# Pair sums and linear responses formed feature-major with wide matmuls, turned to sample-major in one shared PSUM bank, and the Scalar, Vector and Tensor engines' schedules rearranged around it

A Trainium2 kernel in raw Bass, reviewed for correctness before it was run.

## The reference

~~~python
import numpy as np
import jax
import jax.numpy as jnp
def _softmax(x, axis=-1):
    return jax.nn.softmax(x, axis=axis)
def _gelu(x):
    return jax.nn.gelu(x, approximate=True)
def _silu(x):
    return jax.nn.silu(x)
def _sigmoid(x):
    return jax.nn.sigmoid(x)
def _layernorm(x, axis=-1, eps=1e-05):
    m = jnp.mean(x, axis=axis, keepdims=True)
    v = jnp.var(x, axis=axis, keepdims=True)
    return (x - m) / jnp.sqrt(v + eps)
def _scatter_add(tgt, idx, src, axis=0):
    return tgt.at[idx].add(src)
def _segment_sum(src, seg, n):
    return jax.ops.segment_sum(src, seg, n)
kernel_name = 'mk_dlrm_tower_d1_rec_r8_be876a'
def setup_inputs(seed: int=0):
    np.random.seed(seed)
    _w = jnp.asarray
    def _rec_inputs():
        import jax
        import jax.numpy as jnp
        _tk = jax.random.key(seed)
        dense_ctx = jax.random.normal(jax.random.fold_in(_tk, 190), (2048, 16), jnp.float32)
        ids = jnp.stack([jax.random.randint(jax.random.fold_in(_tk, 200 + f), (2048,), 0, v, jnp.int32) for f, v in enumerate([1000, 1250, 1000, 12500, 1000, 1250, 1250, 12500, 1000, 12500, 12500, 12500, 1250, 1250, 12500, 1250])], axis=1)
        tbl_0 = 0.05 * jax.random.normal(jax.random.fold_in(_tk, 500 + 0), (1000, 256), jnp.float32)
        tbl_1 = 0.05 * jax.random.normal(jax.random.fold_in(_tk, 500 + 1), (1250, 256), jnp.float32)
        tbl_2 = 0.05 * jax.random.normal(jax.random.fold_in(_tk, 500 + 2), (1000, 256), jnp.float32)
        tbl_3 = 0.05 * jax.random.normal(jax.random.fold_in(_tk, 500 + 3), (12500, 256), jnp.float32)
        tbl_4 = 0.05 * jax.random.normal(jax.random.fold_in(_tk, 500 + 4), (1000, 256), jnp.float32)
        tbl_5 = 0.05 * jax.random.normal(jax.random.fold_in(_tk, 500 + 5), (1250, 256), jnp.float32)
        tbl_6 = 0.05 * jax.random.normal(jax.random.fold_in(_tk, 500 + 6), (1250, 256), jnp.float32)
        tbl_7 = 0.05 * jax.random.normal(jax.random.fold_in(_tk, 500 + 7), (12500, 256), jnp.float32)
        tbl_8 = 0.05 * jax.random.normal(jax.random.fold_in(_tk, 500 + 8), (1000, 256), jnp.float32)
        tbl_9 = 0.05 * jax.random.normal(jax.random.fold_in(_tk, 500 + 9), (12500, 256), jnp.float32)
        tbl_10 = 0.05 * jax.random.normal(jax.random.fold_in(_tk, 500 + 10), (12500, 256), jnp.float32)
        tbl_11 = 0.05 * jax.random.normal(jax.random.fold_in(_tk, 500 + 11), (12500, 256), jnp.float32)
        tbl_12 = 0.05 * jax.random.normal(jax.random.fold_in(_tk, 500 + 12), (1250, 256), jnp.float32)
        tbl_13 = 0.05 * jax.random.normal(jax.random.fold_in(_tk, 500 + 13), (1250, 256), jnp.float32)
        tbl_14 = 0.05 * jax.random.normal(jax.random.fold_in(_tk, 500 + 14), (12500, 256), jnp.float32)
        tbl_15 = 0.05 * jax.random.normal(jax.random.fold_in(_tk, 500 + 15), (1250, 256), jnp.float32)
        _rk = jax.random.fold_in(_tk, 7)
        W_top1 = 0.125 * jax.random.normal(jax.random.fold_in(_tk, 801), (64, 512), jnp.float32)
        W_top2 = 0.0441942 * jax.random.normal(jax.random.fold_in(_tk, 802), (512, 256), jnp.float32)
        W_top3 = 0.0625 * jax.random.normal(jax.random.fold_in(_tk, 803), (256, 1), jnp.float32)
        b_top1 = jnp.zeros((512,), jnp.float32)
        b_top2 = jnp.zeros((256,), jnp.float32)
        return (dense_ctx, ids, tbl_0, tbl_1, tbl_2, tbl_3, tbl_4, tbl_5, tbl_6, tbl_7, tbl_8, tbl_9, tbl_10, tbl_11, tbl_12, tbl_13, tbl_14, tbl_15, W_top1, b_top1, W_top2, b_top2, W_top3)
    dense_ctx, ids, tbl_0, tbl_1, tbl_2, tbl_3, tbl_4, tbl_5, tbl_6, tbl_7, tbl_8, tbl_9, tbl_10, tbl_11, tbl_12, tbl_13, tbl_14, tbl_15, W_top1, b_top1, W_top2, b_top2, W_top3 = _rec_inputs()
    def _L0_rec_setup():
        import jax, jax.numpy as jnp
        import numpy as np
        B, F, E = (512, 16, 256)
        N_LAYERS = 3
        key = jax.random.key(seed)
        k1, k2, k3 = jax.random.split(key, 3)
        x = jax.random.normal(k1, (B, F, E), dtype=jnp.float32)
        Ws = jax.random.normal(k2, (N_LAYERS, F, F * F), dtype=jnp.float32) * 0.05
        bs = jax.random.normal(k3, (N_LAYERS, F), dtype=jnp.float32) * 0.05
        return {'x': x, 'Ws': Ws, 'bs': bs}
    _L0_rec_all = _L0_rec_setup()
    _L0_rec_in = {k: v for k, v in _L0_rec_all.items() if k in ('Ws', 'bs')}
    del _L0_rec_all
    return {'dense_ctx': dense_ctx, 'ids': ids, 'tbl_0': tbl_0, 'tbl_1': tbl_1, 'tbl_2': tbl_2, 'tbl_3': tbl_3, 'tbl_4': tbl_4, 'tbl_5': tbl_5, 'tbl_6': tbl_6, 'tbl_7': tbl_7, 'tbl_8': tbl_8, 'tbl_9': tbl_9, 'tbl_10': tbl_10, 'tbl_11': tbl_11, 'tbl_12': tbl_12, 'tbl_13': tbl_13, 'tbl_14': tbl_14, 'tbl_15': tbl_15, 'W_top1': W_top1, 'b_top1': b_top1, 'W_top2': W_top2, 'b_top2': b_top2, 'W_top3': W_top3, 'L0_rec_Ws': _L0_rec_in['Ws'], 'L0_rec_bs': _L0_rec_in['bs']}
def reference(dense_ctx, ids, tbl_0, tbl_1, tbl_2, tbl_3, tbl_4, tbl_5, tbl_6, tbl_7, tbl_8, tbl_9, tbl_10, tbl_11, tbl_12, tbl_13, tbl_14, tbl_15, W_top1, b_top1, W_top2, b_top2, W_top3, L0_rec_Ws, L0_rec_bs):
    import jax
    import jax.numpy as jnp
    def _L0_rec_ref(x, Ws, bs):
        import jax, jax.numpy as jnp
        import numpy as np
        B, F, E = (512, 16, 256)
        N_LAYERS = 3
        B_, F_, E_ = x.shape
        n_layers = Ws.shape[0]
        xk = x
        outs = []
        for i in range(n_layers):
            z = jnp.einsum('bfe,bge->bfge', x, xk).reshape(B_, F_ * F_, E_)
            z = jnp.swapaxes(z, 1, 2)
            z = jnp.einsum('bcl,oc->bol', z, Ws[i]) + bs[i][None, :, None]
            z = jax.nn.relu(z)
            z = jnp.sum(z, axis=-1)
            outs.append(z)
            xk = jnp.broadcast_to(z[:, :, None], (B_, F_, E_))
        return jnp.concatenate(outs, axis=1)
    e = jnp.stack([tbl_0[ids[:, 0]], tbl_1[ids[:, 1]], tbl_2[ids[:, 2]], tbl_3[ids[:, 3]], tbl_4[ids[:, 4]], tbl_5[ids[:, 5]], tbl_6[ids[:, 6]], tbl_7[ids[:, 7]], tbl_8[ids[:, 8]], tbl_9[ids[:, 9]], tbl_10[ids[:, 10]], tbl_11[ids[:, 11]], tbl_12[ids[:, 12]], tbl_13[ids[:, 13]], tbl_14[ids[:, 14]], tbl_15[ids[:, 15]]], axis=1)
    z = _L0_rec_ref(e, L0_rec_Ws, L0_rec_bs)
    z = z.reshape(z.shape[0], -1)
    h = jnp.concatenate([z, dense_ctx], axis=1)
    h = jnp.maximum(h @ W_top1 + b_top1, 0.0)
    h = jnp.maximum(h @ W_top2 + b_top2, 0.0)
    y = h @ W_top3
    return y
_drawn_inputs = setup_inputs
def setup_inputs(seed=0):
    import zlib
    import numpy as np
    out = dict(_drawn_inputs(seed))
    spreads = {'b_top1': (0.0, 2.0), 'b_top2': (0.0, 2.0)}
    factors = {'dense_ctx': 8.0}
    for name, (base, spread) in spreads.items():
        noise = np.random.default_rng([zlib.crc32(name.encode()), seed]).standard_normal(out[name].shape)
        drawn = base * np.exp(spread * noise) if base else spread * noise
        out[name] = jnp.asarray(drawn.astype(out[name].dtype))
    for name, factor in factors.items():
        out[name] = (out[name] * factor).astype(out[name].dtype)
    return out
~~~

## The kernel before

This version passed the check below.

~~~python
from contextlib import ExitStack
import numpy as np
import concourse.bass as bass
from concourse import mybir
F32 = mybir.dt.float32
BF16 = mybir.dt.bfloat16
I32 = mybir.dt.int32
U32 = mybir.dt.uint32
ALU = mybir.AluOpType
ACT = mybir.ActivationFunctionType
P = 128
NF = 16
E = 256
HALVES = E // P
NL = 3
GROUPS = 4
GR = P // GROUPS
NSETS = NF // 2 + 1
SET = NF * P
DVE_SETS = 6
PROD_RING = 3
NGRP = (NSETS + 1) // 2
BANK = 512
TQ = 4
TF = NF * HALVES // TQ
PIECES = 2
PO = NF // PIECES
NTT = 2 * PIECES
NACC = 2 * NF
JUNK = 4
def build(nc, tables, ids, w0t, w12t, bias0, bias12, dense, w1, b1, w2, b2, w3,
          identity, sel_out, y_out):
    NB = ids.shape[1] // NF
    TURNS = NB // 2
    H1, H2 = w1.shape[1], w2.shape[1]
    M1, M2 = H1 // P, H2 // P
    MB = M1 + M2
    ND = dense.shape[2]
    KH = NL * NF + ND
    NQ = NB * P // BANK
    QB = BANK // P
    with ExitStack() as ctx:
        def sb(name, shape, dt=F32):
            return ctx.enter_context(nc.sbuf_tensor(name, shape, dt))
        def ps(name, shape):
            return ctx.enter_context(nc.psum_tensor(name, shape, F32))
        def sem(name):
            return ctx.enter_context(nc.semaphore(name))
        x_rows = sb("x_rows", [P, 2, NF, E])
        xt = sb("xt", [P, 2, HALVES, NF, P])
        sq = sb("sq", [P, HALVES, NF, P])
        prod = sb("prod", [P, PROD_RING, HALVES, NF, P])
        prod7 = sb("prod7", [P, HALVES, NF, P])
        prod8 = sb("prod8", [P, HALVES, NF // 2, P])
        relu0 = sb("relu0", [P, 2, 2 * BANK])
        y_sb = sb("y_sb", [P, 2, 2, NF, NF])
        outer = sb("outer", [P, PIECES, PO, NF, NF])
        junk = sb("junk", [P, JUNK, NF * NF], BF16)
        z_cur = sb("z_cur", [P, 2, NL, NF])
        z_all = sb("z_all", [P, NB, KH])
        ids_sb = sb("ids_sb", [P, NB * NF], I32)
        ids_cur = sb("ids_cur", [P, 2, NF], U32)
        w0_sb = sb("w0_sb", [P, HALVES, GR])
        w12_sb = sb("w12_sb", [P, HALVES, 2 * NF])
        bias0_sb = sb("bias0_sb", [P, 1])
        bias12_sb = sb("bias12_sb", [P, 2, NF])
        ident = sb("ident", [P, P])
        sel = sb("sel", [P, 2, NF])
        w1_sb = sb("w1_sb", [KH, H1])
        b1_sb = sb("b1_sb", [P, M1])
        w2_sb = sb("w2_sb", [P, M1, H2])
        b2_sb = sb("b2_sb", [P, M2])
        w3_sb = sb("w3_sb", [P, M2])
        y_row = sb("y_row", [1, NB * P])
        feat = prod[0:KH, 0, 0, :, :].rearrange("p f s -> p (f s)")
        h1 = x_rows[:, :, 0:M1 * BANK // E, :].rearrange("p h f e -> p h (f e)").rearrange(
            "p h (m c) -> p h m c", m=M1)
        h2 = prod7[:, :, :, :].rearrange("p h f s -> p h (f s)")[:, :, 0:M2 * BANK].rearrange(
            "p h (m c) -> p h m c", m=M2)
        z_ps = ps("z_ps", [P, 2, 2 * BANK])
        t_ps = ps("t_ps", [P, TF, P])
        z0_ps = ps("z0_ps", [P, BANK])
        y_ps = ps("y_ps", [P, NF, 2 * NF])
        setup_loaded = sem("setup_loaded")
        zeroed = sem("zeroed")
        ids_loaded = sem("ids_loaded")
        mlp_loaded = sem("mlp_loaded")
        ids_copied = sem("ids_copied")
        gathered = [sem("gathered_even"), sem("gathered_odd")]
        batches_free = sem("batches_free")
        xpose_ready = sem("xpose_ready")
        xpose_moved = sem("xpose_moved")
        dve_prod = sem("dve_prod")
        pool_prod = sem("pool_prod")
        set_done = sem("set_done")
        relu_done = sem("relu_done")
        pairs_summed = sem("pairs_summed")
        z0_moved = sem("z0_moved")
        y_ready = sem("y_ready")
        y_moved = sem("y_moved")
        outer_done = sem("outer_done")
        acc_done = sem("acc_done")
        z_stored = sem("z_stored")
        feat_ps_ready = sem("feat_ps_ready")
        feat_ready = sem("feat_ready")
        h_ready = sem("h_ready")
        h_act_done = sem("h_act_done")
        h_dve_done = sem("h_dve_done")
        out_ready = sem("out_ready")
        out_copied = sem("out_copied")
        stored = sem("stored")
        SETUP_LOADS = 5 + GROUPS
        MLP_LOADS = 6
        GATHER = 16 * NF
        block = ctx.enter_context(nc.Block())
        def done_sets(b, k):
            return NSETS * b + k + 1
        @block.sync
        def _(sp):
            sp.dma_start(ids_sb[:, :], ids).then_inc(ids_loaded, 16)
            sp.dma_start(ident[:, :], identity).then_inc(setup_loaded, 16)
            sp.dma_start(w12_sb[:, :, :], w12t.rearrange("(h p) o -> p h o", p=P)).then_inc(setup_loaded, 16)
            sp.dma_start(sel[:, :, :], sel_out).then_inc(setup_loaded, 16)
            sp.dma_start(bias12_sb[:, :, :].rearrange("p l o -> p (l o)"),
                         bias12.to_broadcast([P, 2 * NF])).then_inc(setup_loaded, 16)
            sp.wait_ge(zeroed, 2)
            sp.dma_start(w0_sb[:, :, 0:NF], w0t.rearrange("(h p) o -> p h o", p=P)).then_inc(setup_loaded, 16)
            for j in range(GROUPS):
                sp.dma_start(bias0_sb[j * GR:j * GR + NF, :], bias0).then_inc(setup_loaded, 16)
            sp.dma_start(z_all[:, :, NL * NF:KH], dense).then_inc(mlp_loaded, 16)
            sp.dma_start(w1_sb[:, :], w1).then_inc(mlp_loaded, 16)
            sp.dma_start(b1_sb[:, :], b1).then_inc(mlp_loaded, 16)
            sp.dma_start(w2_sb[:, :, :], w2.rearrange("(m p) n -> p m n", p=P)).then_inc(mlp_loaded, 16)
            sp.dma_start(b2_sb[:, :], b2).then_inc(mlp_loaded, 16)
            sp.dma_start(w3_sb[:, :], w3).then_inc(mlp_loaded, 16)
            sp.wait_ge(out_copied, NQ)
            sp.dma_start(y_out, y_row[:, :]).then_inc(stored, 16)
            sp.wait_ge(stored, 16)
        @block.gpsimd
        def _(pool):
            def gather(b, turn, par, first):
                if not first:
                    pool.wait_ge(gathered[par], GATHER * turn)
                pool.tensor_copy(ids_cur[:, par, :], ids_sb[:, bass.ds(NF * b, NF)]).then_inc(ids_copied, 1)
                if not first:
                    pool.wait_ge(xpose_ready, TQ * (b - 1))
                pool.wait_ge(ids_copied, b + 1)
                pool.sem_inc(batches_free, 1)
                for f in range(NF):
                    pool.indirect_dma_start(
                        out=x_rows[:, par, f, :], out_offset=None, in_=tables[f],
                        in_offset=bass.IndirectOffsetOnAxis(ap=ids_cur[:, par, f:f + 1], axis=0),
                    ).then_inc(gathered[par], 16)
            def products(b, par, first):
                pool.wait_ge(xpose_moved, 2 * TQ * (b + 1))
                if not first:
                    pool.wait_ge(set_done, done_sets(b - 1, 7))
                d = 7
                pool.tensor_tensor(prod7[:, :, 0:NF - d, :], xt[:, par, :, 0:NF - d, :],
                                   xt[:, par, :, d:NF, :], ALU.mult).then_inc(pool_prod, 1)
                pool.tensor_tensor(prod7[:, :, NF - d:NF, :], xt[:, par, :, NF - d:NF, :],
                                   xt[:, par, :, 0:d, :], ALU.mult).then_inc(pool_prod, 1)
                if not first:
                    pool.wait_ge(set_done, done_sets(b - 1, 8))
                d = NF // 2
                pool.tensor_tensor(prod8[:, :, :, :], xt[:, par, :, 0:d, :],
                                   xt[:, par, :, d:NF, :], ALU.mult).then_inc(pool_prod, 1)
            pool.wait_ge(ids_loaded, 16)
            gather(0, 0, 0, True)
            gather(1, 0, 1, True)
            products(0, 0, True)
            gather(2, 1, 0, False)
            products(1, 1, False)
            gather(3, 1, 1, False)
            with pool.Fori(1, TURNS - 1) as turn:
                for par in range(2):
                    products(2 * turn + par, par, False)
                    gather(2 * turn + par + 2, turn + 1, par, False)
            for par in range(2):
                products(NB - 2 + par, par, False)
        @block.scalar
        def _(act):
            act.wait_ge(setup_loaded, 16 * SETUP_LOADS)
            def move_xt(b, par, q, first):
                half, f0 = q // 2, (q % 2) * TF
                act.wait_ge(xpose_ready, TQ * b + q + 1)
                if not first and q == 0:
                    act.wait_ge(dve_prod, 2 * DVE_SETS * (b - 1))
                    act.wait_ge(pool_prod, 3 * (b - 1))
                    act.wait_ge(y_ready, b - 1)
                act.activation(xt[:, par, half, f0:f0 + TF, :], t_ps[:, :, :], ACT.Copy).then_inc(xpose_moved, 1)
                if not (isinstance(b, int) and b == 0) and q == 0:
                    act.wait_ge(set_done, done_sets(b - 1, 0))
                act.activation(sq[:, half, f0:f0 + TF, :], t_ps[:, :, :], ACT.Square).then_inc(xpose_moved, 1)
            def relu_group(b, par, g, early):
                act.wait_ge(set_done, done_sets(b, min(2 * g + 1, NSETS - 1)))
                if not early:
                    act.wait_ge(pairs_summed, NGRP * b + g - 1)
                ring = (NGRP * par + g) % 2
                n = 2 * BANK if 2 * g + 1 < NSETS else BANK // 2
                act.activation(relu0[:, ring, 0:n], z_ps[:, ring, 0:n], ACT.Relu,
                               bias=bias0_sb[:, :]).then_inc(relu_done, 1)
            def move_y(b, par, first):
                act.wait_ge(y_ready, b + 1)
                if not first:
                    act.wait_ge(outer_done, NTT * (b - 1))
                act.activation(y_sb[:, par, :, :, :].rearrange("p l o f -> p (l o) f"),
                               y_ps[:, :, :].rearrange("p f c -> p c f"), ACT.Copy).then_inc(y_moved, 1)
            def sum_piece(b, par, layer, piece, early):
                act.wait_ge(outer_done, NTT * b + PIECES * (layer - 1) + piece + 1)
                for i in range(PO):
                    o = PO * piece + i
                    if not (early and layer == 1 and o < JUNK):
                        act.wait_ge(acc_done, NACC * b + NF * (layer - 1) + o - JUNK + 1)
                    act.activation(junk[:, o % JUNK, :], outer[:, piece, i, :, :].rearrange("p f g -> p (f g)"),
                                   ACT.Relu, bias=bias12_sb[:, layer - 1, o:o + 1],
                                   accum_out=z_cur[:, par, layer, o:o + 1]).then_inc(acc_done, 1)
            def batch(b, par, first, early, last):
                late = not first
                if late:
                    relu_group(b - 1, 1 - par, NGRP - 1, False)
                move_y(b, par, early)
                if not last:
                    move_xt(b + 1, 1 - par, 0, first)
                relu_group(b, par, 0, first)
                if late:
                    sum_piece(b - 1, 1 - par, 1, 0, early)
                if not last:
                    move_xt(b + 1, 1 - par, 1, first)
                if late:
                    sum_piece(b - 1, 1 - par, 1, 1, early)
                relu_group(b, par, 1, first)
                if not last:
                    move_xt(b + 1, 1 - par, 2, first)
                if late:
                    sum_piece(b - 1, 1 - par, 2, 0, early)
                relu_group(b, par, 2, False)
                if late:
                    sum_piece(b - 1, 1 - par, 2, 1, early)
                if not last:
                    move_xt(b + 1, 1 - par, 3, first)
                relu_group(b, par, 3, False)
            for q in range(TQ):
                move_xt(0, 0, q, True)
            batch(0, 0, True, True, False)
            batch(1, 1, False, True, False)
            with act.Fori(1, TURNS - 1) as turn:
                for par in range(2):
                    batch(2 * turn + par, par, False, False, False)
            batch(NB - 2, 0, False, False, False)
            batch(NB - 1, 1, False, False, True)
            relu_group(NB - 1, 1, NGRP - 1, False)
            for layer in (1, 2):
                for piece in range(PIECES):
                    sum_piece(NB - 1, 1, layer, piece, False)
            act.wait_ge(mlp_loaded, 16 * MLP_LOADS)
            for q in range(NQ):
                for m in range(MB):
                    n = q * MB + m
                    if n % 2 == 0:
                        act.wait_ge(h_ready, n + 1)
                        bank = z_ps[:, (n % 4) // 2, (n % 2) * BANK:(n % 2 + 1) * BANK]
                        if m < M1:
                            act.activation(h1[:, q % 2, m, :], bank, ACT.Relu,
                                           bias=b1_sb[:, m:m + 1]).then_inc(h_act_done, 1)
                        else:
                            act.activation(h2[:, q % 2, m - M1, :], bank, ACT.Relu,
                                           bias=b2_sb[:, m - M1:m - M1 + 1]).then_inc(h_act_done, 1)
        @block.vector
        def _(dve):
            dve.memset(w0_sb[:, :, :], 0.0).then_inc(zeroed, 1)
            dve.memset(bias0_sb[:, :], 0.0).then_inc(zeroed, 1)
            def products(b, par, d, first):
                ring = (d - 1) % PROD_RING
                if d == 1:
                    dve.wait_ge(xpose_moved, 2 * TQ * (b + 1))
                if d > PROD_RING:
                    dve.wait_ge(set_done, done_sets(b, d - PROD_RING))
                elif not first:
                    dve.wait_ge(set_done, done_sets(b - 1, d + DVE_SETS - PROD_RING))
                dve.tensor_tensor(prod[:, ring, :, 0:NF - d, :], xt[:, par, :, 0:NF - d, :],
                                  xt[:, par, :, d:NF, :], ALU.mult).then_inc(dve_prod, 1)
                dve.tensor_tensor(prod[:, ring, :, NF - d:NF, :], xt[:, par, :, NF - d:NF, :],
                                  xt[:, par, :, 0:d, :], ALU.mult).then_inc(dve_prod, 1)
            def outer_piece(b, par, layer, piece, early):
                if layer == 1 and piece == 0:
                    dve.wait_ge(pairs_summed, NGRP * (b + 1))
                    dve.tensor_copy(z_cur[:, par, 0, :], z0_ps[:, 0:NF]).then_inc(z0_moved, 1)
                    dve.wait_ge(z0_moved, b + 1)
                    dve.wait_ge(y_moved, b + 1)
                elif layer == 2 and piece == 0:
                    dve.wait_ge(acc_done, NACC * b + NF)
                if not (early and layer == 1):
                    dve.wait_ge(acc_done, NACC * b + NF * (layer - 1) + PO * (piece - 1))
                z = z_cur[:, par, layer - 1, :]
                y = y_sb[:, par, layer - 1, piece * PO:(piece + 1) * PO, :].rearrange("p o f -> p (o f)")
                dve.tensor_tensor(outer[:, piece, :, :, :].rearrange("p o f g -> p (o f) g"),
                                  y.unsqueeze(2).to_broadcast([P, PO * NF, NF]),
                                  z.unsqueeze(1).to_broadcast([P, PO * NF, NF]), ALU.mult).then_inc(outer_done, 1)
            def keep(b, par):
                dve.wait_ge(acc_done, NACC * (b + 1))
                dve.tensor_copy(z_all[:, bass.ds(b, 1), 0:NL * NF],
                                z_cur[:, par, :, :].rearrange("p l o -> p (l o)").unsqueeze(1)
                                ).then_inc(z_stored, 1)
            def batch(b, par, first, early):
                late = not first
                products(b, par, 1, first)
                if late:
                    outer_piece(b - 1, 1 - par, 1, 0, early)
                products(b, par, 2, first)
                if late:
                    outer_piece(b - 1, 1 - par, 1, 1, early)
                products(b, par, 3, first)
                products(b, par, 4, first)
                if late:
                    outer_piece(b - 1, 1 - par, 2, 0, early)
                products(b, par, 5, first)
                if late:
                    outer_piece(b - 1, 1 - par, 2, 1, early)
                products(b, par, 6, first)
                if late:
                    keep(b - 1, 1 - par)
            batch(0, 0, True, True)
            batch(1, 1, False, True)
            with dve.Fori(1, TURNS) as turn:
                for par in range(2):
                    batch(2 * turn + par, par, False, False)
            for layer in (1, 2):
                for piece in range(PIECES):
                    outer_piece(NB - 1, 1, layer, piece, False)
            keep(NB - 1, 1)
            for q in range(NQ):
                dve.wait_ge(feat_ps_ready, q + 1)
                dve.tensor_copy(feat[:, q * BANK:(q + 1) * BANK],
                                t_ps[0:KH, (q % 2) * QB:(q % 2 + 1) * QB, :].rearrange("p b s -> p (b s)")
                                ).then_inc(feat_ready, 1)
            dve.wait_ge(mlp_loaded, 16 * MLP_LOADS)
            for q in range(NQ):
                for m in range(MB):
                    n = q * MB + m
                    if n % 2:
                        dve.wait_ge(h_ready, n + 1)
                        bank = z_ps[:, (n % 4) // 2, (n % 2) * BANK:(n % 2 + 1) * BANK]
                        dst, bia = ((h1[:, q % 2, m, :], b1_sb[:, m:m + 1]) if m < M1 else
                                    (h2[:, q % 2, m - M1, :], b2_sb[:, m - M1:m - M1 + 1]))
                        dve.tensor_scalar(dst, bank, bia, 0.0, ALU.add, ALU.max).then_inc(h_dve_done, 1)
                dve.wait_ge(out_ready, q + 1)
                dve.tensor_copy(y_row[0:1, q * BANK:(q + 1) * BANK],
                                z0_ps[0:1, :] if q % 2 else y_ps[0:1, :, :].rearrange("p f c -> p (f c)")
                                ).then_inc(out_copied, 1)
        @block.tensor
        def _(pe):
            pe.wait_ge(setup_loaded, 16 * SETUP_LOADS)
            def transposes(b, turn, par, q, first):
                half, f0 = q // 2, (q % 2) * TF
                if q == 0:
                    pe.wait_ge(gathered[par], GATHER * (turn + 1))
                if not (first and q == 0):
                    pe.wait_ge(xpose_moved, 2 * (TQ * b + q))
                for i in range(TF):
                    mm = pe.transpose(t_ps[:, i, :], x_rows[:, par, f0 + i, half * P:(half + 1) * P], ident[:, :])
                mm.then_inc(xpose_ready, 1)
            def form_y(b, par, first):
                pe.wait_ge(xpose_moved, 2 * TQ * (b + 1))
                if not first:
                    pe.wait_ge(y_moved, b)
                for f in range(NF):
                    for half in range(HALVES):
                        mm = pe.matmul(y_ps[:, f, :], xt[:, par, half, f, :], w12_sb[:, half, :],
                                       start=(half == 0), stop=(half == HALVES - 1))
                mm.then_inc(y_ready, 1)
            def contract(b, par, k, first):
                ring = (NGRP * par + k // 2) % 2
                if k % 2 == 0 and not (first and k < 4):
                    pe.wait_ge(relu_done, NGRP * b + k // 2 - 1)
                if 1 <= k <= DVE_SETS:
                    pe.wait_ge(dve_prod, 2 * DVE_SETS * b + 2 * k)
                elif k == 7:
                    pe.wait_ge(pool_prod, 3 * b + 2)
                elif k == 8:
                    pe.wait_ge(pool_prod, 3 * b + 3)
                src = (sq[:, :, :, :] if k == 0 else prod7[:, :, :, :] if k == 7 else
                       prod8[:, :, :, :] if k == 8 else prod[:, (k - 1) % PROD_RING, :, :, :])
                pairs = (NF // 2 if k == 8 else NF) // GROUPS
                col = (k % 2) * BANK
                for half in range(HALVES):
                    for j in range(GROUPS):
                        mm = pe.matmul(z_ps[j * GR:(j + 1) * GR, ring, col:col + pairs * P], w0_sb[:, half, :],
                                       src[:, half, j * pairs:(j + 1) * pairs, :],
                                       start=(half == 0), stop=(half == HALVES - 1))
                mm.then_inc(set_done, 1)
            def sum_pairs(b, par, g, first):
                ring = (NGRP * par + g) % 2
                pe.wait_ge(relu_done, NGRP * b + g + 1)
                if g == 0 and not first:
                    pe.wait_ge(z0_moved, b)
                n = 2 * BANK // P if 2 * g + 1 < NSETS else BANK // 2 // P
                for i in range(n):
                    once = g == 0 and i < BANK // P
                    mm = pe.matmul(z0_ps[:, 0:NF], relu0[:, ring, i * P:(i + 1) * P],
                                   sel[:, 0 if once else 1, :], start=(g == 0 and i == 0),
                                   stop=(g == NGRP - 1 and i == n - 1))
                mm.then_inc(pairs_summed, 1)
            def batch(b, turn, par, first, last):
                form_y(b, par, first)
                if not first:
                    sum_pairs(b - 1, 1 - par, NGRP - 1, False)
                for k in range(NSETS):
                    if k and k % 2 == 0:
                        sum_pairs(b, par, k // 2 - 1, first)
                    contract(b, par, k, first)
                    if k % 2 == 0 and k // 2 < TQ and not last:
                        transposes(b + 1, turn + par, 1 - par, k // 2, False)
            for q in range(TQ):
                transposes(0, 0, 0, q, True)
            batch(0, 0, 0, True, False)
            batch(1, 0, 1, False, False)
            with pe.Fori(1, TURNS - 1) as turn:
                for par in range(2):
                    batch(2 * turn + par, turn, par, False, False)
            batch(NB - 2, TURNS - 1, 0, False, False)
            batch(NB - 1, TURNS - 1, 1, False, True)
            sum_pairs(NB - 1, 1, NGRP - 1, False)
            pe.wait_ge(mlp_loaded, 16 * MLP_LOADS)
            pe.wait_ge(z_stored, NB)
            for q in range(NQ):
                if q >= 2:
                    pe.wait_ge(feat_ready, q - 1)
                for i in range(QB):
                    mm = pe.transpose(t_ps[0:KH, (q % 2) * QB + i, :], z_all[:, q * QB + i, :], ident[:, :])
                mm.then_inc(feat_ps_ready, 1)
            def both_done(n):
                pe.wait_ge(h_act_done, (n + 1) // 2)
                if n // 2:
                    pe.wait_ge(h_dve_done, n // 2)
            for q in range(NQ):
                pe.wait_ge(feat_ready, q + 1)
                for m in range(MB):
                    n = q * MB + m
                    if m == M1:
                        both_done(q * MB + M1)
                    elif n >= 4:
                        both_done(n - 3)
                    bank = z_ps[:, (n % 4) // 2, (n % 2) * BANK:(n % 2 + 1) * BANK]
                    if m < M1:
                        mm = pe.matmul(bank, w1_sb[:, m * P:(m + 1) * P], feat[:, q * BANK:(q + 1) * BANK],
                                       start=True, stop=True)
                    else:
                        for k in range(M1):
                            mm = pe.matmul(bank, w2_sb[:, k, (m - M1) * P:(m - M1 + 1) * P],
                                           h1[:, q % 2, k, :], start=(k == 0), stop=(k == M1 - 1))
                    mm.then_inc(h_ready, 1)
                both_done((q + 1) * MB)
                if q >= 2:
                    pe.wait_ge(out_copied, q - 1)
                for k in range(M2):
                    mm = pe.matmul(z0_ps[0:1, :] if q % 2 else y_ps[0:1, :, :].rearrange("p f c -> p (f c)"),
                                   w3_sb[:, k:k + 1], h2[:, q % 2, k, :], start=(k == 0), stop=(k == M2 - 1))
                mm.then_inc(out_ready, 1)
def kernel(**inputs):
    import concourse.bacc as bacc
    from concourse.bass_utils import run_bass_kernel_spmd as run
    a = {k: np.asarray(v) for k, v in inputs.items()}
    n = a["ids"].shape[0]
    nb = n // P
    ws = a["L0_rec_Ws"]
    bs = a["L0_rec_bs"]
    sel = np.zeros((GROUPS, GR, 2, NF), np.float32)
    for o in range(NF):
        sel[:, o, 0, o] = 1.0
        sel[:, o, 1, o] = 2.0
    arrays = {f"tbl_{f}": a[f"tbl_{f}"] for f in range(NF)}
    arrays |= {
        "ids": a["ids"].reshape(nb, P, NF).transpose(1, 0, 2).reshape(P, nb * NF),
        "w0t": ws[0].T,
        "w12t": ws[1:].reshape(2 * NF, E).T,
        "bias0": bs[0].reshape(NF, 1),
        "bias12": bs[1:].reshape(1, 2 * NF),
        "dense": a["dense_ctx"].reshape(nb, P, -1).transpose(1, 0, 2),
        "w1": a["W_top1"],
        "b1": a["b_top1"].reshape(-1, P).T,
        "w2": a["W_top2"],
        "b2": a["b_top2"].reshape(-1, P).T,
        "w3": a["W_top3"].reshape(-1, P).T,
        "identity": np.eye(P, dtype=np.float32),
        "sel_out": sel.reshape(P, 2, NF),
    }
    arrays = {k: np.ascontiguousarray(v) for k, v in arrays.items()}
    nc = bacc.Bacc("TRN2", target_bir_lowering=False, num_devices=1)
    args = [nc.dram_tensor(f"in_{k}", v.shape, mybir.dt.from_np(v.dtype), kind="ExternalInput").ap()
            for k, v in arrays.items()]
    out = nc.dram_tensor("out_y", (1, n), F32, kind="ExternalOutput").ap()
    build(nc, args[:NF], *args[NF:], out)
    r = run(nc, [{f"in_{k}": v for k, v in arrays.items()}], core_ids=[0])
    return r.results[0]["out_y"].reshape(n, 1)
~~~

## The change

The layer-0 pair sums used many 16-column matmuls, and the per-feature responses used 32 narrow matmuls. The new version streams 512 columns per matmul with the small weights stationary. It gathers pair sums in `zs_ps` by 32-partition quadrant and forms the responses transposed in `turn_ps`. Both are copied to SBUF and turned to sample-major with a few transposes or selector matmuls. The three steps that turn data share one PSUM bank, and the Scalar, Vector and Tensor queues are reordered so that those round trips hide behind the set contractions.

~~~diff
--- before.py
+++ after.py
@@ -52,8 +52,10 @@
         prod = sb("prod", [P, PROD_RING, HALVES, NF, P])
         prod7 = sb("prod7", [P, HALVES, NF, P])
         prod8 = sb("prod8", [P, HALVES, NF // 2, P])
         relu0 = sb("relu0", [P, 2, 2 * BANK])
+        zs_sb = sb("zs_sb", [P, BANK])
+        yt_sb = sb("yt_sb", [P, BANK])
         y_sb = sb("y_sb", [P, 2, 2, NF, NF])
         outer = sb("outer", [P, PIECES, PO, NF, NF])
         junk = sb("junk", [P, JUNK, NF * NF], BF16)
         z_cur = sb("z_cur", [P, 2, NL, NF])
@@ -64,9 +66,9 @@
         w12_sb = sb("w12_sb", [P, HALVES, 2 * NF])
         bias0_sb = sb("bias0_sb", [P, 1])
         bias12_sb = sb("bias12_sb", [P, 2, NF])
         ident = sb("ident", [P, P])
-        sel = sb("sel", [P, 2, NF])
+        sel = sb("sel", [P, 2, GR])
         w1_sb = sb("w1_sb", [KH, H1])
         b1_sb = sb("b1_sb", [P, M1])
         w2_sb = sb("w2_sb", [P, M1, H2])
         b2_sb = sb("b2_sb", [P, M2])
@@ -78,10 +80,10 @@
         h2 = prod7[:, :, :, :].rearrange("p h f s -> p h (f s)")[:, :, 0:M2 * BANK].rearrange(
             "p h (m c) -> p h m c", m=M2)
         z_ps = ps("z_ps", [P, 2, 2 * BANK])
         t_ps = ps("t_ps", [P, TF, P])
-        z0_ps = ps("z0_ps", [P, BANK])
-        y_ps = ps("y_ps", [P, NF, 2 * NF])
+        zs_ps = ps("zs_ps", [P, BANK])
+        turn_ps = ps("turn_ps", [P, BANK])
         setup_loaded = sem("setup_loaded")
         zeroed = sem("zeroed")
         ids_loaded = sem("ids_loaded")
         mlp_loaded = sem("mlp_loaded")
@@ -94,9 +96,13 @@
         pool_prod = sem("pool_prod")
         set_done = sem("set_done")
         relu_done = sem("relu_done")
         pairs_summed = sem("pairs_summed")
+        zs_moved = sem("zs_moved")
+        z0_ready = sem("z0_ready")
         z0_moved = sem("z0_moved")
+        yt_ready = sem("yt_ready")
+        yt_moved = sem("yt_moved")
         y_ready = sem("y_ready")
         y_moved = sem("y_moved")
         outer_done = sem("outer_done")
         acc_done = sem("acc_done")
@@ -199,14 +205,21 @@
                 ring = (NGRP * par + g) % 2
                 n = 2 * BANK if 2 * g + 1 < NSETS else BANK // 2
                 act.activation(relu0[:, ring, 0:n], z_ps[:, ring, 0:n], ACT.Relu,
                                bias=bias0_sb[:, :]).then_inc(relu_done, 1)
+            def move_zs(b):
+                act.wait_ge(pairs_summed, NGRP * (b + 1))
+                act.activation(zs_sb[:, :], zs_ps[:, :], ACT.Copy).then_inc(zs_moved, 1)
+            def move_yt(b):
+                act.wait_ge(yt_ready, b + 1)
+                act.activation(yt_sb[:, :], turn_ps[:, :], ACT.Copy).then_inc(yt_moved, 1)
             def move_y(b, par, first):
                 act.wait_ge(y_ready, b + 1)
                 if not first:
                     act.wait_ge(outer_done, NTT * (b - 1))
-                act.activation(y_sb[:, par, :, :, :].rearrange("p l o f -> p (l o) f"),
-                               y_ps[:, :, :].rearrange("p f c -> p c f"), ACT.Copy).then_inc(y_moved, 1)
+                act.activation(y_sb[:, par, :, :, :].rearrange("p l o (j i) -> p (l o) j i", j=GROUPS),
+                               turn_ps[:, :].rearrange("p (i j c) -> p c j i", i=NF // GROUPS, j=GROUPS),
+                               ACT.Copy).then_inc(y_moved, 1)
             def sum_piece(b, par, layer, piece, early):
                 act.wait_ge(outer_done, NTT * b + PIECES * (layer - 1) + piece + 1)
                 for i in range(PO):
                     o = PO * piece + i
@@ -217,30 +230,32 @@
                                    accum_out=z_cur[:, par, layer, o:o + 1]).then_inc(acc_done, 1)
             def batch(b, par, first, early, last):
                 late = not first
                 if late:
-                    relu_group(b - 1, 1 - par, NGRP - 1, False)
-                move_y(b, par, early)
+                    move_zs(b - 1)
                 if not last:
                     move_xt(b + 1, 1 - par, 0, first)
                 relu_group(b, par, 0, first)
                 if late:
                     sum_piece(b - 1, 1 - par, 1, 0, early)
                 if not last:
                     move_xt(b + 1, 1 - par, 1, first)
+                relu_group(b, par, 1, first)
                 if late:
                     sum_piece(b - 1, 1 - par, 1, 1, early)
-                relu_group(b, par, 1, first)
+                move_yt(b)
                 if not last:
                     move_xt(b + 1, 1 - par, 2, first)
+                move_y(b, par, early)
+                relu_group(b, par, 2, False)
                 if late:
                     sum_piece(b - 1, 1 - par, 2, 0, early)
-                relu_group(b, par, 2, False)
-                if late:
-                    sum_piece(b - 1, 1 - par, 2, 1, early)
                 if not last:
                     move_xt(b + 1, 1 - par, 3, first)
                 relu_group(b, par, 3, False)
+                relu_group(b, par, 4, False)
+                if late:
+                    sum_piece(b - 1, 1 - par, 2, 1, early)
             for q in range(TQ):
                 move_xt(0, 0, q, True)
             batch(0, 0, True, True, False)
             batch(1, 1, False, True, False)
@@ -248,9 +263,9 @@
                 for par in range(2):
                     batch(2 * turn + par, par, False, False, False)
             batch(NB - 2, 0, False, False, False)
             batch(NB - 1, 1, False, False, True)
-            relu_group(NB - 1, 1, NGRP - 1, False)
+            move_zs(NB - 1)
             for layer in (1, 2):
                 for piece in range(PIECES):
                     sum_piece(NB - 1, 1, layer, piece, False)
             act.wait_ge(mlp_loaded, 16 * MLP_LOADS)
@@ -283,10 +298,10 @@
                 dve.tensor_tensor(prod[:, ring, :, NF - d:NF, :], xt[:, par, :, NF - d:NF, :],
                                   xt[:, par, :, 0:d, :], ALU.mult).then_inc(dve_prod, 1)
             def outer_piece(b, par, layer, piece, early):
                 if layer == 1 and piece == 0:
-                    dve.wait_ge(pairs_summed, NGRP * (b + 1))
-                    dve.tensor_copy(z_cur[:, par, 0, :], z0_ps[:, 0:NF]).then_inc(z0_moved, 1)
+                    dve.wait_ge(z0_ready, b + 1)
+                    dve.tensor_copy(z_cur[:, par, 0, :], turn_ps[:, 0:NF]).then_inc(z0_moved, 1)
                     dve.wait_ge(z0_moved, b + 1)
                     dve.wait_ge(y_moved, b + 1)
                 elif layer == 2 and piece == 0:
                     dve.wait_ge(acc_done, NACC * b + NF)
@@ -304,28 +319,29 @@
                                 ).then_inc(z_stored, 1)
             def batch(b, par, first, early):
                 late = not first
                 products(b, par, 1, first)
+                if late and not early:
+                    keep(b - 2, par)
+                products(b, par, 2, first)
                 if late:
                     outer_piece(b - 1, 1 - par, 1, 0, early)
-                products(b, par, 2, first)
+                products(b, par, 3, first)
                 if late:
                     outer_piece(b - 1, 1 - par, 1, 1, early)
-                products(b, par, 3, first)
                 products(b, par, 4, first)
+                products(b, par, 5, first)
                 if late:
                     outer_piece(b - 1, 1 - par, 2, 0, early)
-                products(b, par, 5, first)
+                products(b, par, 6, first)
                 if late:
                     outer_piece(b - 1, 1 - par, 2, 1, early)
-                products(b, par, 6, first)
-                if late:
-                    keep(b - 1, 1 - par)
             batch(0, 0, True, True)
             batch(1, 1, False, True)
             with dve.Fori(1, TURNS) as turn:
                 for par in range(2):
                     batch(2 * turn + par, par, False, False)
+            keep(NB - 2, 0)
             for layer in (1, 2):
                 for piece in range(PIECES):
                     outer_piece(NB - 1, 1, layer, piece, False)
             keep(NB - 1, 1)
@@ -345,9 +361,9 @@
                                     (h2[:, q % 2, m - M1, :], b2_sb[:, m - M1:m - M1 + 1]))
                         dve.tensor_scalar(dst, bank, bia, 0.0, ALU.add, ALU.max).then_inc(h_dve_done, 1)
                 dve.wait_ge(out_ready, q + 1)
                 dve.tensor_copy(y_row[0:1, q * BANK:(q + 1) * BANK],
-                                z0_ps[0:1, :] if q % 2 else y_ps[0:1, :, :].rearrange("p f c -> p (f c)")
+                                (zs_ps if q % 2 else turn_ps)[0:1, :]
                                 ).then_inc(out_copied, 1)
         @block.tensor
         def _(pe):
             pe.wait_ge(setup_loaded, 16 * SETUP_LOADS)
@@ -359,22 +375,36 @@
                     pe.wait_ge(xpose_moved, 2 * (TQ * b + q))
                 for i in range(TF):
                     mm = pe.transpose(t_ps[:, i, :], x_rows[:, par, f0 + i, half * P:(half + 1) * P], ident[:, :])
                 mm.then_inc(xpose_ready, 1)
-            def form_y(b, par, first):
-                pe.wait_ge(xpose_moved, 2 * TQ * (b + 1))
+            def form_yt(b, par, first):
                 if not first:
-                    pe.wait_ge(y_moved, b)
-                for f in range(NF):
-                    for half in range(HALVES):
-                        mm = pe.matmul(y_ps[:, f, :], xt[:, par, half, f, :], w12_sb[:, half, :],
+                    pe.wait_ge(z0_moved, b)
+                for half in range(HALVES):
+                    for j in range(GROUPS):
+                        mm = pe.matmul(turn_ps[j * GR:(j + 1) * GR, :], w12_sb[:, half, :],
+                                       xt[:, par, half, j * GROUPS:(j + 1) * GROUPS, :],
                                        start=(half == 0), stop=(half == HALVES - 1))
+                mm.then_inc(yt_ready, 1)
+            def form_y(b):
+                pe.wait_ge(yt_moved, b + 1)
+                for i in range(NF // GROUPS):
+                    mm = pe.transpose(turn_ps[:, i * P:(i + 1) * P], yt_sb[:, i * P:(i + 1) * P], ident[:, :])
                 mm.then_inc(y_ready, 1)
+            def form_z0(b):
+                pe.wait_ge(zs_moved, b + 1)
+                pe.wait_ge(y_moved, b + 1)
+                for i in range(BANK // P):
+                    mm = pe.matmul(turn_ps[:, 0:NF], zs_sb[:, i * P:(i + 1) * P], sel[:, 0, 0:NF],
+                                   start=(i == 0), stop=(i == BANK // P - 1))
+                mm.then_inc(z0_ready, 1)
             def contract(b, par, k, first):
                 ring = (NGRP * par + k // 2) % 2
                 if k % 2 == 0 and not (first and k < 4):
                     pe.wait_ge(relu_done, NGRP * b + k // 2 - 1)
-                if 1 <= k <= DVE_SETS:
+                if k == 0:
+                    pe.wait_ge(xpose_moved, 2 * TQ * (b + 1))
+                elif k <= DVE_SETS:
                     pe.wait_ge(dve_prod, 2 * DVE_SETS * b + 2 * k)
                 elif k == 7:
                     pe.wait_ge(pool_prod, 3 * b + 2)
                 elif k == 8:
@@ -392,26 +422,33 @@
             def sum_pairs(b, par, g, first):
                 ring = (NGRP * par + g) % 2
                 pe.wait_ge(relu_done, NGRP * b + g + 1)
                 if g == 0 and not first:
-                    pe.wait_ge(z0_moved, b)
-                n = 2 * BANK // P if 2 * g + 1 < NSETS else BANK // 2 // P
-                for i in range(n):
-                    once = g == 0 and i < BANK // P
-                    mm = pe.matmul(z0_ps[:, 0:NF], relu0[:, ring, i * P:(i + 1) * P],
-                                   sel[:, 0 if once else 1, :], start=(g == 0 and i == 0),
-                                   stop=(g == NGRP - 1 and i == n - 1))
+                    pe.wait_ge(zs_moved, b)
+                for k in range(2 * g, min(2 * g + 2, NSETS)):
+                    n = BANK if k < NSETS - 1 else BANK // 2
+                    j = k % GROUPS
+                    mm = pe.matmul(zs_ps[j * GR:(j + 1) * GR, 0:n],
+                                   sel[:, 0 if k == 0 else 1, :],
+                                   relu0[:, ring, (k % 2) * BANK:(k % 2) * BANK + n],
+                                   start=(k < GROUPS), stop=(k + GROUPS >= NSETS), skip_group_check=True)
                 mm.then_inc(pairs_summed, 1)
             def batch(b, turn, par, first, last):
-                form_y(b, par, first)
-                if not first:
-                    sum_pairs(b - 1, 1 - par, NGRP - 1, False)
                 for k in range(NSETS):
-                    if k and k % 2 == 0:
+                    if k in (2, 4, 6):
                         sum_pairs(b, par, k // 2 - 1, first)
                     contract(b, par, k, first)
+                    if k == 0 and not first:
+                        sum_pairs(b - 1, 1 - par, NGRP - 1, False)
                     if k % 2 == 0 and k // 2 < TQ and not last:
                         transposes(b + 1, turn + par, 1 - par, k // 2, False)
+                    if k == 1 and not first:
+                        form_z0(b - 1)
+                    if k == 3:
+                        form_yt(b, par, first)
+                    if k == 4:
+                        form_y(b)
+                sum_pairs(b, par, NGRP - 2, first)
             for q in range(TQ):
                 transposes(0, 0, 0, q, True)
             batch(0, 0, 0, True, False)
             batch(1, 0, 1, False, False)
@@ -420,8 +457,9 @@
                     batch(2 * turn + par, turn, par, False, False)
             batch(NB - 2, TURNS - 1, 0, False, False)
             batch(NB - 1, TURNS - 1, 1, False, True)
             sum_pairs(NB - 1, 1, NGRP - 1, False)
+            form_z0(NB - 1)
             pe.wait_ge(mlp_loaded, 16 * MLP_LOADS)
             pe.wait_ge(z_stored, NB)
             for q in range(NQ):
                 if q >= 2:
@@ -453,9 +491,9 @@
                 both_done((q + 1) * MB)
                 if q >= 2:
                     pe.wait_ge(out_copied, q - 1)
                 for k in range(M2):
-                    mm = pe.matmul(z0_ps[0:1, :] if q % 2 else y_ps[0:1, :, :].rearrange("p f c -> p (f c)"),
+                    mm = pe.matmul((zs_ps if q % 2 else turn_ps)[0:1, :],
                                    w3_sb[:, k:k + 1], h2[:, q % 2, k, :], start=(k == 0), stop=(k == M2 - 1))
                 mm.then_inc(out_ready, 1)
 def kernel(**inputs):
     import concourse.bacc as bacc
@@ -464,9 +502,9 @@
     n = a["ids"].shape[0]
     nb = n // P
     ws = a["L0_rec_Ws"]
     bs = a["L0_rec_bs"]
-    sel = np.zeros((GROUPS, GR, 2, NF), np.float32)
+    sel = np.zeros((GROUPS, GR, 2, GR), np.float32)
     for o in range(NF):
         sel[:, o, 0, o] = 1.0
         sel[:, o, 1, o] = 2.0
     arrays = {f"tbl_{f}": a[f"tbl_{f}"] for f in range(NF)}
@@ -482,9 +520,9 @@
         "w2": a["W_top2"],
         "b2": a["b_top2"].reshape(-1, P).T,
         "w3": a["W_top3"].reshape(-1, P).T,
         "identity": np.eye(P, dtype=np.float32),
-        "sel_out": sel.reshape(P, 2, NF),
+        "sel_out": sel.reshape(P, 2, GR),
     }
     arrays = {k: np.ascontiguousarray(v) for k, v in arrays.items()}
     nc = bacc.Bacc("TRN2", target_bir_lowering=False, num_devices=1)
     args = [nc.dram_tensor(f"in_{k}", v.shape, mybir.dt.from_np(v.dtype), kind="ExternalInput").ap()
~~~

## The check

The check is the build for the chip, then a run in the instruction-level simulator with its race detector on. The run must end, and the outputs must be finite and agree with the reference within bounds. The ways it can end:

A. it passes
B. a data race: two accesses to the same memory (SBUF, PSUM or DRAM) that nothing orders, a PSUM bank conflict among them
C. a semaphore race: a wait that different increments can meet, or an increment or clear that is not ordered with a wait and can change what the wait sees
D. deadlock or hang: instructions wait on each other for ever, whether the build finds the cycle, the simulator stops, or the run times out
E. NaN or inf turns up in an output or on the way
F. wrong values: finite, but they differ from the reference by more than the check allows
G. a read of memory that was never written or still holds another tile's data, or an access out of bounds
H. the build refuses the kernel: no space, an operand or instruction that the hardware rules do not allow, or a check of the builder such as low-precision accumulation
I. the chip stops the program with an error

## The review, before the run

Constants: NB = 16, NSETS = 9, NGRP = 5, TQ = 4. Per batch there are 9 `set_done`, 5 `relu_done`, 5 `pairs_summed`, 8 `xpose_moved`, 12 `dve_prod`, 4 `outer_done` and 32 `acc_done`.

**`turn_ps` (one bank, three writers per batch).**
- `form_yt(b)` waits `z0_moved >= b`, so the Vector read of batch b-1 is over.
- `form_y(b)` waits `yt_moved >= b+1`, after the Scalar copy.
- `form_z0(b)` waits `y_moved >= b+1`, after `move_y`, and also `zs_moved`.
- The Vector copy waits `z0_ready >= b+1`.

The chain is closed, so no two engines hold the bank together.

**`zs_ps`.** Set k goes to quadrant k % 4 and starts for k < 4. Quadrant 0 receives k = 0, 4, 8; the others receive two sets each. By the Trainium skill's "PSUM — Partial Sum Buffer" page, a start clears bits only in the quadrants written. The old `contract` already relied on that with four interleaved groups in one bank. k = 8 touches 256 columns; the other 256 keep k = 0 + 4, as they should. The next batch's first write waits `zs_moved >= b`. `move_zs(b)` waits `pairs_summed >= 5(b+1)`.

**`zs_sb`, `yt_sb` reuse.** `move_zs(b)` needs `sum_pairs(b, 4)`, which follows `form_z0(b-1)` on the Tensor queue. `move_yt(b+1)` needs `form_yt(b+1)`, which follows `form_y(b)`.

**`xt` reuse.** `move_xt(b+1, 0)` still waits `y_ready >= b`. That count now comes after both `form_yt` and `form_y` of b-1. The `xpose_moved` wait dropped with the old `form_y` reappears in `contract` at k = 0, ahead of `form_yt`.

**Deadlock, steady batch b.**
- `move_zs(b-1)` needs `sum_pairs(b-1, 4)`, after `contract(b, 0)`. That needs `relu_done` 5b-1 and 5b, both reached at the end of Scalar batch b-1.
- `sum_piece(b-1, 1, 0)` needs `form_z0(b-1)`, after `contract(b, 1)`. That needs only `products(b, 1)`.
- `relu_group(b, 1)` needs set 3, hence `products(b, 3)`, which follows an outer piece already satisfied.
- `move_yt(b)` comes after set 3 and precedes `move_y(b)`. The Tensor queue reaches `form_y` after set 4 and the third transpose group. That group needs only `move_xt` q = 1.
- `relu_group(b, 4)` needs set 8 and `pairs_summed` 5b+3, given by `sum_pairs(b, 2)` before it.
- `keep(b-2)` waits `acc_done >= 32(b-1)`, reached by the last `sum_piece` of Scalar batch b-1. That does not depend on Vector batch b.

The tail also closes: `sum_pairs(15, 4)`, `move_zs(15)`, `form_z0(15)`, then the last outer pieces.

**`keep`.** The loop stores batches 0 to 13, then 14 and 15: 16 increments for `z_stored >= NB`. Parity matches. Scalar's next write to that half of `z_cur` waits for a later Vector `outer_done`.

**Rings.** Group 5b+g reuses the slot two groups back. `relu_done >= 5b+g-1` and `pairs_summed >= 5b+g-1` cover `z_ps` and `relu0`.

**Layout.** `turn_ps[(j,c),(i,s)]` transposes to column i·128 + j·32 + c, with f = 4j+i. The `"p (i j c) -> p c j i"` view against `"p l o (j i)"` matches. `form_z0` sums four blocks through the unit selector; factors 1 and 2 were applied earlier.

**Uninitialised reads.** `sel` and `w0_sb` are padded with zeros to 32 columns, so every row of `zs_ps` is written and finite. All of `turn_ps` is written before each full-bank copy.

**Numerics.** All fp32; only the order of the sum changes.

**Output phase.** `zs_ps` and `turn_ps` are reused after `zs_moved >= 16` and `z_stored >= 16`.

**Space.** PSUM is 4+2+1+1 = 8 banks. SBUF sums to 211,876 bytes per partition. The Trainium skill's "SBUF — State Buffer" page gives about 208 KiB usable. It fits with about 0.9 KB to spare, enough for small padding.

The least trusted places are that margin and the `zs_ps` group. Its quadrant-0 stop covers only 256 of 512 columns, under `skip_group_check=True`. Neither shows a concrete failure.

A 86%, B 3%, C 1%, D 2%, E 0.5%, F 2%, G 1%, H 4%, I 0.5%.

Forecast: A

## The result

The version passed the check.

## An earlier try

An earlier version of this change failed with a data race:

~~~text
RaceCondition: Single-core race (core 0)
WRITE(sq) without proper synchronization with prior op READ(sq) which is PE instruction #39, but this WRITE is only synchronized with PE instructions through #32.
Prior Instruction I-1666 :  PE Matmult out=[dt.float32@z_ps_set+131072:[[2048, 32], [1, 512]]] in=[dt.float32@sq_set+3072:[[4096, 128], [1, 512]], dt.float32@w0_sb_set+32:[[64, 128], [1, 32]]] start_tensor_calc=False stop_tensor_calc=True tile_size=(128, 32) tile_position=(0, 64) 
Current Instruction I-492 : ACT Activation out=[dt.float32@sq_set+3072:[[4096, 128], [1, 1024]]] in=[dt.float32@t_ps_set:[[1024, 128], [1, 1024]], 0, 1, 0] func=ActivationFunctionType.Square  update:S[xpose_moved]++1
~~~

From that version to this one:

~~~diff
--- before.py
+++ after.py
@@ -401,7 +401,9 @@
                 ring = (NGRP * par + k // 2) % 2
                 if k % 2 == 0 and not (first and k < 4):
                     pe.wait_ge(relu_done, NGRP * b + k // 2 - 1)
-                if 1 <= k <= DVE_SETS:
+                if k == 0:
+                    pe.wait_ge(xpose_moved, 2 * TQ * (b + 1))
+                elif k <= DVE_SETS:
                     pe.wait_ge(dve_prod, 2 * DVE_SETS * b + 2 * k)
                 elif k == 7:
                     pe.wait_ge(pool_prod, 3 * b + 2)
~~~

## Why

**The read of `sq` in `contract(b, 0)`.** The old `form_y` opened each Tensor batch with a wait on `xpose_moved`, and every later instruction on that queue inherited it. The change moves that work to k = 3 and k = 4, so set 0 now comes first. The present version has `pe.wait_ge(xpose_moved, 2 * TQ * (b + 1))` in the `k == 0` arm. That is 8(b+1), all four quarters' `xt` and `sq` copies.

The earlier try shows that this line is needed in batch 0. Its diff to the present version is that wait alone.

The reported numbers can be counted out from 1 over transposes and matmuls. The prologue's four `transposes(0, 0, 0, q, True)` make 4·8 = 32. `contract(0, 0)` then takes #33 to #40, with half 1, j = 2 as #39. The printed operands agree: `sq_set+3072` is half 1, f = 8, and tile position (0, 64) is j = 2.

The writer is the Square of `move_xt(0, 0, 3, True)`. It has seen only `xpose_ready` 4, which is #32.

The race names just this quarter because the transposes for q = 3 had already waited for `xpose_moved >= 6`, covering quarters 0 to 2. Half 1, j = 2 is the first read of quarter 3. The Square that fills it came after the read.

From batch 1 on, the wait `relu_done >= 5b-1` at k = 0 looks to cover the same read: `relu_group(b-1, 3)` gives that count and follows batch b's fourth `move_xt` on Scalar. Batch 0 skips that wait through `first and k < 4`.

`xt` was not exposed in the same way. `form_yt` runs after `contract(b, 3)`, whose `dve_prod` wait follows the Vector queue's own `xpose_moved >= 8(b+1)`.

In the other direction, the Square for batch b+1 waits `done_sets(b, 0)` = 9b+1, after the last matmul of `contract(b, 0)`.

**`turn_ps`.** One bank serves three writes per batch.
- `form_y` waits `yt_moved >= b + 1`. No other wait covers this: the nearest Scalar count on the Tensor queue is `relu_done >= 5b+2`, which precedes `move_yt(b)`. Without the line, the transposes could read `yt_sb` early and overwrite the bank under the Scalar copy (not run).
- `form_z0` waits `zs_moved >= b + 1`. Without it the matmuls could read `zs_sb` before `move_zs` (not run).
- Its `y_moved` wait, and the `z0_moved` wait in `form_yt`, look covered by other counts as well. `relu_group(b, 2)` follows `move_y(b)` on Scalar. `products(b, 3)` follows the z0 copy on Vector. They state the intent.

**`zs_ps`.** Sets 0 to 3 start their own quadrants through `start=(k < GROUPS)`. Quadrant 0 adds sets 0, 4 and 8; each other quadrant adds two sets. With `start=(k == 0)`, the other quadrants would get no start of their own, in batch 0 or later (not run). The four unit-selector matmuls in `form_z0` then add the four column blocks.

**Layout.** `xt[:, par, half, j * GROUPS:(j + 1) * GROUPS, :]` uses `GROUPS` as the number of features per group. This is right because NF // GROUPS is also 4. The final view then puts f = 4j + i in order.

**Space.** The tensors sum to 211,876 bytes per partition, and the build accepted them.

**Not settled.** The runs do not show which of the overlapping waits could be removed. They do not show whether the new schedule is faster.

## On a chip

No run on a chip is shown. The Trainium skill's "PSUM — Partial Sum Buffer" page says that two engines in one bank and quadrant at once raise `PSUM_COLLISION`, so the handovers of `turn_ps` and `zs_ps` rest on the semaphores in the code holding on silicon. Timing, the purpose of the change, is also left open.

## The review in hindsight

The forecast was right. The deciding steps were the counts: `turn_ps` closed through `z0_moved`, `yt_moved`, `zs_moved` and `y_moved`, and the steady-batch walk through all three queues.

There is one real flaw. The review wrote: "The `xpose_moved` wait dropped with the old `form_y` reappears in `contract` at k = 0, ahead of `form_yt`." It noticed that the wait had moved, but listed it under `xt` and tied it to `form_yt`.

`form_yt` would have been covered anyway by `contract(b, 3)` and `dve_prod`. The buffer that needs the wait is `sq` (in batch 0, where no `relu_done` wait precedes the read), read by `contract(b, 0)`, the only set whose source comes from Scalar. The review has no line for `sq` in either direction.

`src = (sq[:, :, :, :] if k == 0 ...` beside the `k == 0` arm would have shown this. The earlier try failed at exactly that read.

The low-trust places it named, the SBUF margin and the `zs_ps` stop flags, gave no trouble.

## What to carry to other kernels

When a step that held a wait is moved later in an in-order queue, list every instruction that relied on that wait silently and find each one a new cover. In the earlier try the moved response step left the first batch's read of `sq` without one, and the race detector stopped the run.

Check partial cover by counting. In batch 0 earlier waits ordered three of the four quarters, and only the last quarter was open.
